# A change to a kernel

A Trainium2 kernel in raw Bass. Each change is traced through the code before it is run; then its result is given, and at the end why.

## The inputs

From the reference program:

~~~python
kernel_name = 'mk_adaln_ffn_d2_seqx_r8_da0e74'
~~~

The reference program's inputs, by name, type and shape:

~~~text
x: float32 [128, 32, 128]
fside_BxS_0: float32 [128, 32]
cond_1024: float32 [128, 128]
L0_ffn_gate_weight: float32 [8, 128]
L0_ffn_gate_bias: float32 [8]
L0_ffn_up_weights: float32 [8, 64, 128]
L0_ffn_down_weights: float32 [8, 128, 64]
L0_ffn_shared_up_weight: float32 [256, 128]
L0_ffn_shared_down_weight: float32 [128, 256]
L1_cond_Wz: float32 [256, 128]
L1_cond_bz: float32 [128]
L1_cond_Wr: float32 [256, 128]
L1_cond_br: float32 [128]
L1_cond_Wh: float32 [256, 128]
L1_cond_bh: float32 [128]
L1_cond_Wp: float32 [128, 128]
L1_cond_bp: float32 [128]
L1_ffn_ln1_w: float32 [128]
L1_ffn_ln1_b: float32 [128]
L1_ffn_w_qkv: float32 [128, 384]
L1_ffn_w_proj: float32 [128, 128]
L1_ffn_ln2_w: float32 [128]
L1_ffn_ln2_b: float32 [128]
L1_ffn_gate_w: float32 [128, 8]
L1_ffn_gate_b: float32 [8]
L1_ffn_w1: float32 [8, 128, 512]
L1_ffn_w2: float32 [8, 512, 128]
~~~

## The kernel

This version passes the check below. Parts that the changes do not touch are left out, as marked.

~~~python
import concourse.bass as bass
from concourse import mybir
from contextlib import ExitStack
F32 = mybir.dt.float32
BF16 = mybir.dt.bfloat16
I32 = mybir.dt.int32
ALU = mybir.AluOpType
ACT = mybir.ActivationFunctionType
AX = mybir.AxisListType
P = 128
B, N, D = 128, 32, 128
T = B * N
G = T // P
# ... lines 14 to 39 left out
def sinkhorn(nc, io, consts, K, KT, u_last, v_last, early, x_n):
    ident, ones = consts.ident, consts.ones
    LOADS = 4
    GL, BL, W = G // LOADS, B // LOADS, T // LOADS
    TI = HG // TJ
    WIDE = 32
    with ExitStack() as ctx:
# ... lines 47 to 94 left out
        with nc.Block() as block:
            @block.sync
            def _(sp):
# ... lines 98 to 101 left out
                for c in range(LOADS):
                    sp.dma_start(KT[:, c * W:(c + 1) * W], io["x_t"][:, c * W:(c + 1) * W]).then_inc(xt_in[c], 16)
# ... lines 104 to 150 left out
            def _(act):
                fn = nc.scalar.activation
                for c in range(LOADS):
                    act.wait_ge(x_in[c], 16)
                    fn(K[:, c * W:(c + 1) * W], K[:, c * W:(c + 1) * W], ACT.Exp, scale=-1.0 / MU).then_inc(s["k_exp"], 1)
                for c in range(LOADS):
                    act.wait_ge(xt_in[c], 16)
                    fn(KT[:, c * W:(c + 1) * W], KT[:, c * W:(c + 1) * W], ACT.Exp, scale=-1.0 / MU).then_inc(s["kt_exp"], 1)
# ... lines 159 to 321 left out
class Schedule:
    J, JR, STEPS = 6, 4, 4
    ORDER = (4, 5, 0, 1, 2, 3)
    QS = N // STEPS
    PAIRS = QS * J
    UPS_FIRST = 24
# ... lines 328 to 330 left out
    def __init__(self):
        J, STEPS = self.J, self.STEPS
        self.shared = [self.ORDER[p % J] >= self.JR for p in range(self.PAIRS)]
        ups = list(range(self.UPS_FIRST, self.PAIRS))
        downs = [p for p in range(self.PAIRS) if p not in self.LEAD_DOWNS]
        self.slots = []
        for t in range(N):
            here = []
            for s in range(3 if t % 2 else 2):
                behind = (t + 1) // STEPS + 1
                due = [p for p in downs if p // J <= behind]
# ... lines 342 to 351 left out
        for t in range(N):
            for s, (what, p) in enumerate(self.slots[t]):
# ... lines 354 to 361 left out
                if what == "down" and p % J == J - 1:
                    self.add_at[t].append(p // J)
        lead = list(range(self.UPS_FIRST))
# ... lines 365 to 369 left out
        self.last_gate = [max(self.gates[p] for p in range(q * J, q * J + J) if not self.shared[p]) for q in range(self.QS)]
# ... lines 371 to 373 left out
def plan_ffn_gru(nc, io, consts, K, KT, u_last, v_last, pt_n, x_n, x1, ys, early, late, w1, w2, w_ready):
    ident = consts.ident
    E, GE = 8, 4
    CH = 4
    W = 512
    CB = CH * BG
    CHS = G // CH
    PARTS = 2
    TP = N // PARTS
    Z, R, C = range(3)
    S = Schedule()
    J, JR, STEPS, QS, ORDER = S.J, S.JR, S.STEPS, S.QS, S.ORDER
    SLOTS_H = S.UPS_FIRST
    wx, wh, wp, bias, h_in, up, down = early.wx, early.wh, early.wp, early.bias, early.h_in, early.up, early.down
    gate_w, gate_b, prefer = early.gate_w, early.gate_b, early.prefer
    cw_d = nc.dram_tensor("cw_d", (E, T), F32, kind="Internal").ap()
    with ExitStack() as ctx:
# ... lines 391 to 405 left out
        relu = mem.sb("relu", [P, S.RELUS, W])
        act2 = mem.sb("act2", [P, SLOTS_H - T // W, W])
        cw_b = mem.sb("cw_b", [P, 2, JR, W])
# ... lines 409 to 413 left out
        ps_h = [mem.ps(f"ps_h{k}", [P, W]) for k in range(2)]
        ps_y = [mem.ps(f"ps_y{k}", [P, W]) for k in range(2)]
# ... lines 416 to 426 left out
        u_turned, u_out, timed, u_mm, pt_ready, l_mm, scored, dve_s, weighed, w_mm, w_first, w_second, w_out, w_back0, w_back1 = (
            mem.sem("p_" + n) for n in ("u_turned", "u_out", "timed", "u_mm", "pt_ready", "l_mm", "scored", "dve", "weighed", "w_mm",
# ... lines 429 to 432 left out
        def held(p):
            k = p % SLOTS_H
            first = SLOTS_H - T // W
            return act2[:, k, :] if k < first else KT[:, (k - first) * W:(k - first + 1) * W]
# ... lines 437 to 441 left out
        with nc.Block() as block:
            @block.sync
            def _(sp):
                def repeat(q):
                    tok = slice(q * W, (q + 1) * W)
                    for half in range(2):
                        sp.dma_start(cw_b[half * 64:half * 64 + 64, q % 2],
                                     cw_d[:, tok].rearrange("(j h) w -> h j w", h=2)[half][None].broadcast_to([64, JR, W])
                                     ).then_inc(w_back[q % 2], 16)
                sp.wait_ge(w_first, 1)
                sp.dma_start(cw_d[:, 0:W], cw_t[:, 0:W]).then_inc(w_out, 16)
# ... lines 453 to 455 left out
                sp.dma_start(cw_d[:, W:4 * W], cw_t[:, W:4 * W]).then_inc(w_out, 16)
                sp.wait_ge(w_out, 32)
                repeat(1)
                for q in range(2, QS):
                    sp.wait_ge(gated, S.last_gate[q - 2])
                    repeat(q)
                    if q == 2:
                        sp.wait_ge(w_second, 4)
                        sp.dma_start(cw_d[:, 4 * W:T], cw_t[:, 4 * W:T]).then_inc(w_out, 16)
                        sp.wait_ge(w_out, 48)
                    if q == 3:
                        sp.dma_start(w1[:], io["w1"]).then_inc(w_ready, 16)
                        sp.dma_start(w2[:], io["w2"]).then_inc(w_ready, 16)
                sp.dma_start(late.w_qkv[:].rearrange("p k d -> p (k d)"), io["w_qkv"]).then_inc(late.loaded, 16)
                sp.dma_start(late.w_proj[:, 0:D], io["w_proj"]).then_inc(late.loaded, 16)
                sp.dma_start(late.gate_w[:], io["gate_w1"]).then_inc(late.loaded, 16)
                sp.dma_start(late.gate_b[:], io["gate_b1"].broadcast_to([P, 8])).then_inc(late.loaded, 16)
                sp.dma_start(late.ln1_wb[:], io["ln1_wb"]).then_inc(late.loaded, 16)
                sp.dma_start(late.ln2_wb[:], io["ln2_wb"]).then_inc(late.loaded, 16)
            @block.gpsimd
            def _(pool):
                for c in range(CHS):
                    nc.gpsimd.tensor_tensor(K[:, c * W:(c + 1) * W].rearrange("p (n q g) -> p n q g", n=STEPS, q=BG),
                                            KT_nqg[:, c * STEPS:(c + 1) * STEPS], v_qg[:, None].broadcast_to([P, STEPS, BG, G]),
                                            ALU.mult).then_inc(timed, 1)
            @block.tensor
            def _(pe):
                mm = nc.tensor.matmul
                def spread_u(c):
                    if c >= 2:
                        pe.wait_ge(pt_ready, c - 1)
                    for k in range(STEPS):
                        n = c * STEPS + k
                        last = nc.tensor.transpose(ps_u[c % 2][:, k * B:(k + 1) * B], u_t[:, n:n + 1].broadcast_to([P, P]), ident[:])
                    last.then_inc(u_mm, 1)
                def logits(q):
                    part, first = divmod(q * STEPS, TP)
                    for k in range(STEPS):
                        n = q * STEPS + k
                        last = mm(ps_l[part][:, first + k, :], pt_n[:, n * B:(n + 1) * B], gate_w[:], start=True, stop=True)
                    last.then_inc(l_mm, 1)
                def turn_weights(q):
                    if q >= 4 and q < 7:
                        pe.wait_ge(w_first, q - 3)
                    for k in range(STEPS):
                        last = nc.tensor.transpose(ps_w[q][0:E, k * B:(k + 1) * B], cw[:, q * STEPS + k, :], ident[:])
                    last.then_inc(w_mm, 1)
                def hidden(p):
                    q, k = divmod(p, J)
                    j = ORDER[k]
                    if p >= 2:
                        pe.wait_ge(relu_done, S.relus[p - 2])
                    mm(ps_h[p % 2][:], up[:, j * P:(j + 1) * P], pt_n[:, q * W:(q + 1) * W], start=True, stop=True).then_inc(h_mm, 1)
                def output(p):
                    q, k = divmod(p, J)
                    if k == 0 and q >= 2:
                        pe.wait_ge(y_read, q - 1)
                    if p < S.UPS_FIRST and S.shared[p]:
                        pe.wait_ge(squared, S.squares[p])
                    else:
                        pe.wait_ge(gated, S.gates[p])
                    mm(ps_y[q % 2][:], down[:, ORDER[k], :], held(p), start=k == 0, stop=k == J - 1).then_inc(y_mm, 1)
                def ffn(slots):
                    for what, p in slots:
                        if what == "up":
                            hidden(p)
                        else:
                            output(p)
                def from_x(t):
                    if t % STEPS == 0:
                        pe.wait_ge(y_read, t // STEPS + 1)
                    if t >= 1:
                        pe.wait_ge(z_done, t)
                    mm(ps_r[:, 0:B], wx[:, R, :], x1[:, :, t, :], start=True, stop=False)
                    mm(ps_z[:, 0:B], wx[:, Z, :], x1[:, :, t, :], start=True, stop=False)
                    mm(ps_c[t % 2][:, 0:B], wx[:, C, :], x1[:, :, t, :], start=True, stop=False)
                for q in range(BG):
                    rows = slice(q * N, (q + 1) * N)
                    last = mm(ps_ut[rows, :], u_last[rows, :], ident[rows, rows], start=True, stop=True)
                last.then_inc(u_turned, 1)
                pe.wait_ge(u_out, 1)
                spread_u(0)
                spread_u(1)
                pe.wait_ge(early.gate_in, 32)
# ... lines 540 to 557 stand in the diff
                    output(p)
                pe.wait_ge(weighed, 2)
# ... lines 560 to 571 stand in the diff
                from_x(0)
                for t in range(N):
                    q, k = divmod(t, STEPS)
                    slots = S.slots[t]
                    if k == 0:
                        if q >= 1:
                            pe.wait_ge(h_done, q)
                        h = quarters(h_in)
                    else:
                        pe.wait_ge(y_done, t)
                        h = ys[:, :, t - 1, :]
                    mm(ps_r[:, 0:B], wh[:, R, :], h, start=False, stop=True).then_inc(gates_mm, 1)
                    mm(ps_z[:, 0:B], wh[:, Z, :], h, start=False, stop=True).then_inc(gates_mm, 1)
                    ffn(slots[:1])
                    pe.wait_ge(rh_done, t + 1)
                    mm(ps_c[t % 2][:, 0:B], wh[:, C, :], rh[:], start=False, stop=True).then_inc(c_mm, 1)
                    if t + 1 < N:
                        from_x(t + 1)
                    ffn(slots[1:2])
                    if k == STEPS - 1 and q < QS - 1:
                        pe.wait_ge(y_done, t + 1)
                        mm(ps_p[:, 0:B], wp[:], ys[:, :, t, :], start=True, stop=True).then_inc(p_mm, 1)
                    ffn(slots[2:])
            @block.scalar
            def _(act):
                fn = nc.scalar.activation
                def rectify(p):
                    n = S.relus[p]
                    act.wait_ge(h_mm, p + 1)
                    if n > S.RELUS:
                        taken = S.relu_order[n - S.RELUS - 1]
                        if taken in S.squares:
                            act.wait_ge(squared, S.squares[taken])
                        else:
                            act.wait_ge(gated, S.gates[taken])
                    fn(relu[:, n % S.RELUS, :], ps_h[p % 2][:], ACT.Relu).then_inc(relu_done, 1)
                def square(p):
                    n = S.relus[p]
                    act.wait_ge(relu_done, n)
                    if p >= SLOTS_H:
                        act.wait_ge(y_mm, S.ys[p - SLOTS_H])
                    fn(held(p), relu[:, n % S.RELUS, :], ACT.Square).then_inc(squared, 1)
                def ffn(ops):
                    for what, p in ops:
                        if what == "relu":
                            rectify(p)
                        else:
                            square(p)
                act.wait_ge(u_turned, 1)
                nc.scalar.copy(u_t[:], ps_ut).then_inc(u_out, 1)
# ... lines 622 to 631 stand in the diff
                        act.wait_ge(l_mm, QS)
                        fn(scores[:, TP:N, :], ps_l[1], ACT.Sigmoid).then_inc(scored, 1)
                    rectify(p)
                    square(p)
                act.wait_ge(early.gru_in, 80)
                for t in range(N):
                    q, k = divmod(t, STEPS)
                    act.wait_ge(gates_mm, t * 2 + 1)
                    fn(gate[:, R, :], ps_r[:, 0:B], ACT.Sigmoid, bias=bias[:, R:R + 1]).then_inc(r_done, 1)
                    act.wait_ge(gates_mm, t * 2 + 2)
                    fn(gate[:, Z, :], ps_z[:, 0:B], ACT.Sigmoid, bias=bias[:, Z:Z + 1]).then_inc(z_done, 1)
                    act.wait_ge(c_mm, t + 1)
                    fn(gate[:, C, :], ps_c[t % 2][:, 0:B], ACT.Tanh, bias=bias[:, C:C + 1]).then_inc(c_done, 1)
                    ops = S.act_at[t]
                    if k == STEPS - 1 and q < QS - 1:
                        ffn(ops[:1])
                        act.wait_ge(p_mm, q + 1)
                        fn(h_in[:], ps_p[:, 0:B], ACT.Tanh, bias=bias[:, 3:4]).then_inc(h_done, 1)
                        ffn(ops[1:])
                    else:
                        ffn(ops)
            @block.vector
            def _(dve):
                v = nc.vector
                tt = v.tensor_tensor
                def gating(p):
                    q, k = divmod(p, J)
                    if S.shared[p]:
                        dve.wait_ge(relu_done, S.relus[p])
                        if p >= SLOTS_H:
                            dve.wait_ge(y_mm, S.ys[p - SLOTS_H])
                        r = relu[:, S.relus[p] % S.RELUS, :]
                        tt(held(p), r, r, ALU.mult).then_inc(gated, 1)
                    else:
                        dve.wait_ge(squared, S.squares[p])
                        dve.wait_ge(w_back[q % 2], 32 * (q // 2) + 32)
                        tt(held(p), held(p), cw_b[:, q % 2, ORDER[k], :], ALU.mult).then_inc(gated, 1)
                def add(q):
                    dve.wait_ge(y_mm, S.ys[q * J + J - 1])
                    tt(x1[:, :, q * STEPS:(q + 1) * STEPS, :].rearrange("p q n g -> p n q g"),
                       ps_y[q % 2][:].rearrange("p (n q g) -> p n q g", q=BG, n=STEPS),
                       x_n[:, q * W:(q + 1) * W].rearrange("p (n q g) -> p n q g", q=BG, n=STEPS), ALU.add).then_inc(y_read, 1)
                for c in range(CHS):
                    dve.wait_ge(u_mm, c + 1)
                    dve.wait_ge(timed, c + 1)
                    tt(pt_n[:, c * W:(c + 1) * W], ps_u[c % 2][:], K[:, c * W:(c + 1) * W], ALU.mult).then_inc(pt_ready, 1)
                c = Chain(dve, dve_s)
                def weigh(part):
                    ns = slice(part * TP, (part + 1) * TP)
                    wide = [P, TP, E]
                    dve.wait_ge(scored, part + 1)
                    c.step(tt(biased[:], scores[:, ns, :], gate_b[:, None, :].broadcast_to(wide), ALU.add))
                    quad = biased[:].rearrange("p g (q h w) -> p (g q) h w", q=2, w=2)
                    c.step(tt(pair_hi[:], quad[:, :, :, 0], quad[:, :, :, 1], ALU.max))
                    c.step(tt(pair_lo[:], quad[:, :, :, 0], quad[:, :, :, 1], ALU.min))
                    c.step(tt(best[:], pair_hi[:, :, 0], pair_hi[:, :, 1], ALU.max))
                    c.step(tt(second[:], pair_hi[:, :, 0], pair_hi[:, :, 1], ALU.min))
                    c.step(tt(third[:], pair_lo[:, :, 0], pair_lo[:, :, 1], ALU.max))
                    c.step(tt(second[:], second[:], third[:], ALU.max))
                    c.step(tt(best[:], best[:], second[:], ALU.add))
                    gs = best[:].rearrange("p (g q) -> p g q", q=2)
                    c.step(tt(gmask[:, :, 0], gs[:, :, 0], gs[:, :, 1], ALU.is_ge))
                    c.step(tt(gmask[:, :, 1], gs[:, :, 0], gs[:, :, 1], ALU.is_lt))
                    c.step(tt(biased[:].rearrange("p g (q w) -> p (g q) w", q=2),
                              biased[:].rearrange("p g (q w) -> p (g q) w", q=2),
                              gmask[:].rearrange("p g q -> p (g q)")[:, :, None].broadcast_to([P, 2 * TP, GE]), ALU.mult))
                    for n in range(2):
                        c.step(v.tensor_reduce(top[:], biased[:], AX.X, ALU.max))
                        c.step(tt(eq[:], biased[:], top[:, :, None].broadcast_to(wide), ALU.is_equal))
                        c.step(tt(eq[:], eq[:], prefer[:, None, :].broadcast_to(wide), ALU.mult))
                        c.step(v.tensor_reduce(top[:], eq[:], AX.X, ALU.max))
                        c.step(tt(hot[:, n], eq[:], top[:, :, None].broadcast_to(wide), ALU.is_equal))
                        if n == 0:
                            c.step(v.scalar_tensor_tensor(out=biased[:], in0=hot[:, 0], scalar=-1e30, in1=biased[:],
                                                          op0=ALU.mult, op1=ALU.add))
                    c.step(tt(hot[:, 0], hot[:, 0], hot[:, 1], ALU.add))
                    c.step(tt(cw[:, ns, :], hot[:, 0], scores[:, ns, :], ALU.mult))
                    c.step(v.tensor_reduce(top[:], cw[:, ns, :], AX.X, ALU.add))
                    c.step(v.tensor_scalar(top[:], top[:], 1e-20, None, ALU.add))
                    c.step(v.reciprocal(top[:], top[:]))
                    v.scalar_tensor_tensor(out=cw[:, ns, :], in0=cw[:, ns, :], scalar=2.5, in1=top[:, :, None].broadcast_to(wide),
                                           op0=ALU.mult, op1=ALU.mult).then_inc(weighed, 1)
                    dve.wait_ge(weighed, part + 1)
                dve.wait_ge(early.pref, 1)
                dve.wait_ge(early.gate_in, 32)
                for part in range(PARTS):
# ... lines 718 to 722 left out
                for q in range(QS // 2, QS):
                    dve.wait_ge(w_mm, q + 1)
                    v.tensor_copy(cw_t[:, q * W:(q + 1) * W], ps_w[q][0:E, :]).then_inc(w_second, 1)
# ... lines 726 to 788 left out
        self.before = mem.sb("before", [P, P], BF16)
# ... lines 790 to 799 left out
def norm_first(nc, io, consts, ys, x1, xn_t, xh, rows, late, setup, tables):
# ... lines 801 to 804 left out
    with ExitStack() as ctx:
# ... lines 806 to 817 left out
        with nc.Block() as block:
            @block.gpsimd
            def _(pool):
                g = nc.gpsimd
                E, J, R, DK = E_MOE, 4, 4, 8
# ... lines 823 to 826 left out
                c.step(g.affine_select(out=block_mask[:], in_=block_mask[:], compare_op=ALU.is_ge, fill=0.0, base=0,
                                       pattern=[[-DK, J], [-J * DK, R]], channel_multiplier=1))
                c.step(g.affine_select(out=block_mask[:], in_=block_mask[:], compare_op=ALU.is_ge, fill=0.0,
                                       base=DK - 1, pattern=[[DK, J], [J * DK, R]], channel_multiplier=-1))
# ... lines 831 to 835 left out
                g.tensor_copy(vb[:].rearrange("p k b j r e -> p (k b j) r e")[:, :, :, DK],
                              row_mask[:, None, :].broadcast_to([P, 2 * 8 * J, R])).then_inc(setup.ones_in, 1)
# ... lines 838 to 848 left out
                c.step(g.memset(tables.nobody[:, TOKEN:TOKEN + 1], float(T)))
# ... lines 850 to 993 left out
E_MOE, HID = 8, 4 * D
TILES = T // P + E_MOE - 1
TABLE = TILES + 1
CAP = P + T
# ... lines 998 to 1018 left out
def attend_and_route(nc, io, consts, xn_t, rows, late, setup, tables, sorted_x):
    ident, ones = consts.ident, consts.ones
    E = E_MOE
# ... lines 1022 to 1024 left out
    J, R, DK = 4, 4, 8
    DE = DK + 1
    CT = CB * N
    A = CB * J
    SCALE = 1.0 / float(DK) ** 0.5
    S = RouteGroups()
# ... lines 1031 to 1035 left out
    before, every, carry, carry_first, lane = setup.before, setup.every, setup.carry, setup.carry_first, setup.lane
# ... lines 1037 to 1039 left out
    with ExitStack() as ctx:
        mem = Memory(nc, ctx)
        head_mask = mem.sb("head_mask", [P, J])
        warm = mem.sb("warm", [P, 1])
        qs = mem.sb("qs", [P, CB, N])
        km = mem.sb("km", [P, CB, J, N])
        vn = mem.sb("vn", [P, 2, CT])
        most = mem.sb("most", [P, R, GR * J])
        prob = mem.sb("prob", [P, 2, GR * J, R, N])
        prob_t = mem.sb("prob_t", [P, GR, J, P])
# ... lines 1050 to 1059 left out
        logits = mem.sb("logits1", [P, G, E])
# ... lines 1061 to 1081 left out
        ps_t = mem.ps("ps_pt", [P, J * P])
        ps_o = mem.ps("ps_o", [P, J * P])
# ... lines 1084 to 1097 left out
        with nc.Block() as block:
# ... lines 1099 to 1137 left out
            def _(pe):
# ... lines 1139 to 1169 left out
                def turn(c, k):
# ... lines 1171 to 1175 left out
                    for g, bank in enumerate((ps_t, ps_o)):
                        if g == 1 and past(c, 1):
                            pe.wait_ge(on_done, c)
                        for j in range(J):
                            last = nc.tensor.transpose(bank[:, j * P:(j + 1) * P],
                                                       prob[:, k, g * J + j].rearrange("p r n -> p (r n)"), ident[:])
                        last.then_inc(t_mm, 1)
                def mix(c, k):
                    pe.wait_ge(t_out, c * 2 + 2)
                    pe.wait_ge(v_out, c + 1)
                    for g in range(GR):
                        for j in range(J):
                            for q in range(BG):
                                at = (g * J + j) * R * DE
# ... lines 1190 to 1260 left out
            def _(act):
# ... lines 1262 to 1264 left out
                def heads_apart(c):
# ... lines 1266 to 1269 left out
                    for j in range(J):
# ... lines 1271 to 1319 left out
            def _(dve):
# ... lines 1321 to 1329 left out
                def below_most(k):
# ... lines 1331 to 1337 left out
                    tt(prob[:, k % 2].rearrange("p a r n -> p r a n"), scores_view,
                       most[:, :, :, None].broadcast_to([P, R, GR * J, N]), ALU.subtract).then_inc(sub_done, 1)
# ... lines 1340 to 1374 left out
                def choose(n):
# ... lines 1376 to 1379 left out
                    c.step(tt(logits[:, gs, :], rows[:, gs, D:WIDE], rows[:, gs, ROOT:ROOT + 1].broadcast_to(wide), ALU.mult))
                    c.step(tt(logits[:, gs, :], logits[:, gs, :], gate_bias[:, None, :].broadcast_to(wide), ALU.add))
                    c.step(v.tensor_reduce(top[:, gs], logits[:, gs, :], AX.X, ALU.max))
                    c.step(tt(eq[:, gs, :], logits[:, gs, :], top[:, gs, None].broadcast_to(wide), ALU.is_equal))
# ... lines 1384 to 1445 left out
                c.step(ts(tables.skip[:], short[:], float(T), None, ALU.mult))
# ... lines 1447 to 1451 left out
def experts(nc, io, consts, late, tables, w1, w2, w_ready, sorted_x):
    ident = consts.ident
    ln2_wb = late.ln2_wb
    E = E_MOE
# ... lines 1456 to 1459 left out
    with ExitStack() as ctx:
# ... lines 1461 to 1478 left out
        with nc.Block() as block:
# ... lines 1480 to 1490 left out
            def _(pool):
                for d in range(TILES):
# ... lines 1493 to 1495 left out
                    nc.gpsimd.indirect_dma_start(out, bass.IndirectOffsetOnAxis(ap=token_i[:, d:d + 1], axis=0),
                                                 yb[:, k, :], None, bounds_check=T - 1, oob_is_err=False).then_inc(stored[k], 16)
# ... lines 1498 to 1600 left out
def adaln_ffn(nc, io):
    with ExitStack() as ctx:
        keep = Memory(nc, ctx)
        buf_a = keep.sb("buf_a", [P, T])
        buf_b = keep.sb("buf_b", [P, T])
        buf_x1 = keep.sb("x1", [P, T])
        buf_c = keep.sb("buf_c", [P, T])
        buf_d = keep.sb("buf_d", [P, T])
# ... lines 1609 to 1629 left out
def kernel(**inputs):
# ... lines 1631 to 1636 left out
    xs = a["x"][order].reshape(T, D)
    wz, wr, wh = (a[f"L1_cond_W{k}"] for k in "zrh")
    laid = {
        "x": xs,
        "x_t": xs.T,
        "x_nt": a["x"].transpose(2, 1, 0).reshape(D, T),
        "cond_t": a["cond_1024"].T,
        "cond_s": a["cond_1024"][order].T,
        "r_t": a["fside_BxS_0"][order].reshape(G, P).T,
        "gate_w0_t": a["L0_ffn_gate_weight"].T,
        "gate_b0": a["L0_ffn_gate_bias"].reshape(1, -1),
        "up0_t": np.concatenate([a["L0_ffn_up_weights"].reshape(-1, D), a["L0_ffn_shared_up_weight"]]).T,
        "down0_t": np.concatenate([a["L0_ffn_down_weights"].transpose(0, 2, 1).reshape(-1, D),
                                   a["L0_ffn_shared_down_weight"].T]),
# ... lines 1651 to 1669 left out
~~~

## The check

Each version is built for the chip and then run in the instruction-level simulator with its race detector on. The run must end, and the outputs must be finite and agree with the reference within bounds. A version can fail by a data race, a semaphore race, a deadlock, NaN or inf, wrong values, a read of memory that it has not written, or a refusal by the build. The simulator fills memory that was never written with NaN and refuses most reads of bytes that still belong to an earlier tile. The race detector takes semaphore waits and drains, with what follows from them, as order. Queue order serves between TensorE's matmuls and transposes, except in the row-tile case below; on another engine it does not order a compute instruction's write after an earlier compute instruction's read, whatever the distance. It also counts as data races, when nothing orders them, two engines on one PSUM bank and 32-partition quadrant, reads included; two matmuls from different row tiles of one tiling mode into one bank and quadrant; and two Pool instructions in which different Q7 cores both read or both write the same 16 partitions, the cores being counted from each operand's start partition. A wait on an engine's compute instruction covers its earlier compute instructions. Most reads of SBUF or PSUM bytes last written under another tensor's name are refused, padding included.

## Change 1, to the kernel above

~~~diff
--- before.py
+++ after.py
@@ -540,18 +540,27 @@
                 pe.wait_ge(early.ffn_in, 48)
                 for q in range(QS):
                     pe.wait_ge(pt_ready, q + 1)
-                    logits(q)
-                    hidden(2 * q)
-                    hidden(2 * q + 1)
-                    if q + 2 < QS:
-                        spread_u(q + 2)
+                    if q == 0:
+                        for p in range(J):
+                            hidden(p)
+                            if p == 1:
+                                spread_u(2)
+                            if p == 3:
+                                spread_u(3)
+                        logits(0)
+                    else:
+                        logits(q)
+                        hidden(2 * q + 4)
+                        hidden(2 * q + 5)
+                        if q + 3 < QS:
+                            spread_u(q + 3)
                     if q == QS - 2:
                         pe.wait_ge(pt_ready, QS)
                         pe.wait_ge(weighed, 1)
                         pe.wait_ge(scored, 1)
                         for w in range(QS // 2):
                             turn_weights(w)
-                for p in range(2 * QS, 20):
+                for p in range(2 * QS + 4, 22):
                     hidden(p)
                 pe.wait_ge(w_first, QS // 2)
                 for p in S.LEAD_DOWNS[:4]:
@@ -560,12 +569,10 @@
                 pe.wait_ge(scored, 2)
                 for w in range(QS // 2, QS):
                     turn_weights(w)
-                for p in range(20, 22):
+                for p in range(22, S.UPS_FIRST):
                     hidden(p)
                 for p in S.LEAD_DOWNS[4:]:
                     output(p)
-                for p in range(22, S.UPS_FIRST):
-                    hidden(p)
                 pe.wait_ge(early.gru_in, 80)
                 pe.wait_ge(w_second, 4)
                 pe.wait_ge(scored, 2)
@@ -622,10 +629,10 @@
                 act.wait_ge(early.gate_in, 32)
                 fn(warm[:], gate_b[:], ACT.Sigmoid)
                 for p in range(S.UPS_FIRST):
-                    if p == QS - 2:
+                    if p == QS + 2:
                         act.wait_ge(l_mm, QS // 2)
                         fn(scores[:, 0:TP, :], ps_l[0], ACT.Sigmoid).then_inc(scored, 1)
-                    if p == 2 * QS - 2:
+                    if p == 2 * QS + 2:
                         for q in range(QS // 2):
                             act.wait_ge(w_mm, q + 1)
                             nc.scalar.copy(cw_t[:, q * W:(q + 1) * W], ps_w[q][0:E, :]).then_inc(w_first, 1)
~~~

### Trace

1. The diff, hunk by hunk.
 - PE loop, q == 0: `hidden(0..5)` run first, with `spread_u(2)` after p == 1 and `spread_u(3)` after p == 3, then `logits(0)`. This touches `ps_h`, `ps_u`, `ps_l[0]`, h_mm, u_mm and l_mm.
 - PE loop, q >= 1: `logits(q)`, `hidden(2q+4)`, `hidden(2q+5)`, `spread_u(q+3)`. The tail loop becomes p = 20, 21.
 - PE after `turn_weights(4..7)`: `hidden(22)` and `hidden(23)` now run before `S.LEAD_DOWNS[4:]`.
 - ACT: the first sigmoid moves from p == 6 to p == 10, and the `w_mm` waits, the `cw_t` copies and the second sigmoid move from p == 14 to p == 18.

2. Constants: N = 32, STEPS = 4, QS = 8, J = 6, UPS_FIRST = SLOTS_H = 24, W = 512, T = 4096, T // W = 8. The hidden sequence is 0..5 at q=0; 6,7 at q=1; 8,9 at q=2; 10,11 at q=3; 12,13 at q=4; 14,15 at q=5; 16,17 at q=6; 18,19 at q=7; then 20,21 and 22,23. Order and count are kept, so `h_mm` p+1 still means hidden p.

3. Does each hidden find its `pt_n` chunk? `hidden(p)` reads chunk p // 6. `hidden(0..5)` read chunk 0 after pt_ready 1. `hidden(6)` reads chunk 1 after pt_ready 2. `hidden(12)` reads chunk 2 after pt_ready 5, and `hidden(23)` reads chunk 3. All are covered. `up` is covered by `early.ffn_in` 48, and `gate_w` by `early.gate_in` 32, both ahead of the loop.

4. Can the earlier `spread_u` overwrite a bank still being read? `spread_u(c)` waits `pt_ready` c-1, which is DVE's read of chunk c-2 from the same `ps_u[c % 2]`. `spread_u(3)` needs pt_ready 2, which needs u_mm 2 from `spread_u(1)`, already issued. The last, `spread_u(7)` at q=4, needs pt_ready 6, which needs u_mm 6 from `spread_u(5)` at q=2. The wait inside the function closes both the bank question and the cycle question.

5. Does ACT at p == 10 block PE? It has finished relus 0..9 and waits l_mm 4, which is `logits(3)`. PE reaches that after `hidden(9)`, which needs only relu 7. No cycle there.

6. Does ACT at p == 18 block PE? It has finished relus 0..17 and waits w_mm 1..4. PE issues `turn_weights(0..3)` in q == 6 after `hidden(17)`, which needs relu 15. PE also needs pt_ready 8, scored 1 (given at ACT p == 10) and weighed 1. u_mm 8 comes from `spread_u(7)` at q=4, so DVE can complete all eight chunks and go on. ACT then waits l_mm 8; `logits(7)` precedes `hidden(18)`, whose wait is relu 16. `hidden(20)` waits relu 18, which needs only h_mm 19. No cycle is found.

7. `hidden(22)` and `hidden(23)` before `LEAD_DOWNS[4:]`: they wait relus 20 and 21, and ACT waits only h_mm and its own earlier squares there. `ps_h` and `ps_y` are separately allocated. The order of outputs, hence the `y_mm` counts, is unchanged. The placement of `ps_w` and `ps_l` is left out; their mutual PE order and the waits ahead of them stay.

8. Which waits did ACT lose between p == 14 and p == 18? The `w_mm` wait followed PE's `pe.wait_ge(pt_ready, QS)`, and pt_ready 8 follows DVE's `dve.wait_ge(timed, c + 1)` with c = 7. So in the old code every ACT instruction from p == 14 on came after all eight Pool multiplies. `hidden(16)` itself also came after pt_ready 8, being outside the loop.

9. What does ACT write at p = 16 and 17? `square(p)` writes `held(p)`. With `first` = 24 - 8 = 16, `held(16)` is `KT[:, 0:512]` and `held(17)` is `KT[:, 512:1024]`. Who else uses KT? Pool reads `KT_nqg[:, c * STEPS:(c + 1) * STEPS]` for c = 0..7, each incrementing `timed`.

10. Which columns does Pool's c = 7 trip read? The line defining `KT_nqg` is left out. `KT` is loaded from `x_t` = `xs.T`, with `xs` being `a["x"][order].reshape(T, D)`, so a column is b * 32 + n. Index n is innermost, and a view indexed n, q, g must stride over all of KT. Trip 7 takes n = 28..31 for every b, thus columns 28..31, 60..63 and so on. `KT[:, 0:512]` holds b = 0..15 and contains such columns. The accesses overlap.

11. What orders `square(16)` after that read now? It waits relu_done of its own relu. `rectify(16)` waits h_mm 17. `hidden(16)` is issued at q = 6 after `pe.wait_ge(pt_ready, 7)`, but before the `pt_ready, QS` wait, which stands after `hidden(17)`. pt_ready 7 implies only timed 7, so Pool trips 0..6. ACT's other waits are u_turned 1 and `early.gate_in` 32 at its start, l_mm 4 (pt_ready 4) and its own squares; `spread_u(7)` implied only pt_ready 6. Nothing covers timed 8. `square(17)` has the same gap. `square(18)` comes after w_mm 4 and is covered.

12. Could an engine rule give the order? Pool and ACT are different engines, and the Trainium skill's overview says engines run in parallel and synchronize only through semaphores. No chain joins Pool's trip 7 to ACT's `square(16)`.

13. Weighing: semaphore counts, slot reuse and progress hold on the printed lines. The met fault is the write of `KT[:, 0:512]` by ACT unordered against Pool's last strided read of KT, a write after read between engines. It rests on the b-major layout of KT, which the host's layout supports. The forecast is that the race detector reports a data race there.

Verdict before the run: it fails with a data race (chance of passing: 6 in 100).

### Result

The version failed with a data race.

~~~text
RaceCondition: Single-core race (core 0)
WRITE(buf_b) without proper synchronization with prior op READ(buf_b) which is Pool instruction #122, but this WRITE is only synchronized with Pool instructions through #121.
Prior Instruction I-623 :  PL TensorTensor out=[dt.float32@buf_a_set+3584:[[4096, 128], [1, 512]]] in=[dt.float32@buf_b_set+28:[[4096, 128], [1, 4], [32, 4], [128, 32]], dt.float32@v_last_set:[[128, 128], [0, 4], [1, 4], [4, 32]]] op=AluOpType.mult  update:S[p_timed]++1
Current Instruction I-1348 : ACT Activation wait:S[f_relu_done]>=17 out=[dt.float32@buf_b_set:[[4096, 128], [1, 512]]] in=[dt.float32@relu_set+1024:[[1536, 128], [1, 512]], 0, 1, 0] func=ActivationFunctionType.Square  update:S[f_squared]++1
~~~

## Trying a fix

Steps 8 to 11 found this fault: Activation I-1348 is `square(16)` writing `buf_b` columns 0 to 511, and Pool #122, I-623, is trip c = 7, reading from offset 28. Only #121 is covered. ACT must wait for `timed` 8, directly before p = 16, which covers 17 too.

~~~diff
--- before.py
+++ after.py
@@ -633,4 +633,6 @@
                         act.wait_ge(l_mm, QS // 2)
                         fn(scores[:, 0:TP, :], ps_l[0], ACT.Sigmoid).then_inc(scored, 1)
+                    if p == SLOTS_H - T // W:
+                        act.wait_ge(timed, CHS)
                     if p == 2 * QS + 2:
                         for q in range(QS // 2):
~~~

`SLOTS_H - T // W` is 16 and `CHS` is 8, so both `square(16)` and `square(17)` follow all eight Pool reads. The Pool trips wait for nothing inside the block, so the added wait closes no cycle, and `timed` reaches 8 exactly once. The moved lines of the change stay. What remains is a second fault that the first one hid, perhaps through the left-out placement of `ps_w` and `ps_l`; the waits traced around them make that unlikely. Chance of passing: 90 in 100.

The patched version passed the check.

The run confirms that the wait removes the reported race, and the check found no second fault behind it; the patched version was not run on a chip. The patch cures the fault. Standing before `rectify(p)`, it also holds back the relu of p = 16, which touches no `KT`, so that overlap with the last Pool trip is given up. Placing the wait between `rectify(p)` and `square(p)` would leave that relu free and still order both squares.

## Why change 1 failed

The rule, from the Trainium skill's overview, is that engines synchronize only through semaphores and that unsynced access to the same memory is a real hazard. Before the change, both the place of `hidden(16)` after the loop and ACT's `w_mm` waits at p = 14 put the squares behind pt_ready 8. On a chip, a late Pool trip could read squared activations and spoil `pt_n`. How often that would happen was not run.

The trace in hindsight. The forecast was right, and by the real cause. Step 11 decided it, with steps 9 and 10 giving the overlap.

Step 6 is false in "relu 18, which needs only h_mm 19": `rectify(18)` also stands behind ACT's w_mm 1..4 and l_mm 8 waits. Step 7 is false in "ACT waits only h_mm and its own earlier squares there": `square` also waits relu_done n. Neither changes the finding.

Step 10 inferred the left-out `KT_nqg` line from the host layout, and the message's access pattern confirms it. The second pair in step 11, `square(17)`, is not named by the message. The patched version orders it by the same wait.

To carry over. When work is moved earlier on one engine, list the buffers that this work and the stages it releases touch, and find which waits ordered them against the earlier readers and writers on every other engine.
